# A separate bf16 tile for the shifted ids from which the one-hot operands are made

A Trainium2 kernel in raw Bass, reviewed for correctness before it was run.

## The reference

~~~python
import numpy as np
import jax
import jax.numpy as jnp
def _softmax(x, axis=-1):
    return jax.nn.softmax(x, axis=axis)
def _gelu(x):
    return jax.nn.gelu(x, approximate=True)
def _silu(x):
    return jax.nn.silu(x)
def _sigmoid(x):
    return jax.nn.sigmoid(x)
def _layernorm(x, axis=-1, eps=1e-05):
    m = jnp.mean(x, axis=axis, keepdims=True)
    v = jnp.var(x, axis=axis, keepdims=True)
    return (x - m) / jnp.sqrt(v + eps)
def _scatter_add(tgt, idx, src, axis=0):
    return tgt.at[idx].add(src)
def _segment_sum(src, seg, n):
    return jax.ops.segment_sum(src, seg, n)
kernel_name = 'mk_dlrm_tower_d1_rec_r8_d95882'
def setup_inputs(seed: int=0):
    np.random.seed(seed)
    _w = jnp.asarray
    def _rec_inputs():
        import jax
        import jax.numpy as jnp
        _tk = jax.random.key(seed)
        ids = jnp.stack([jax.random.randint(jax.random.fold_in(_tk, 200 + f), (2048,), 0, v, jnp.int32) for f, v in enumerate([1000, 12500, 1000, 1000, 125000, 1000, 1250, 1250, 1000, 1250, 1000, 12500, 1000, 12500, 1000, 1250, 1250, 1000, 1000, 12500, 1250, 1250, 1250, 12500, 1000, 1250, 1000])], axis=1)
        tbl_0 = 0.05 * jax.random.normal(jax.random.fold_in(_tk, 500 + 0), (1000, 128), jnp.float32)
        tbl_1 = 0.05 * jax.random.normal(jax.random.fold_in(_tk, 500 + 1), (12500, 128), jnp.float32)
        tbl_2 = 0.05 * jax.random.normal(jax.random.fold_in(_tk, 500 + 2), (1000, 128), jnp.float32)
        tbl_3 = 0.05 * jax.random.normal(jax.random.fold_in(_tk, 500 + 3), (1000, 128), jnp.float32)
        tbl_4 = 0.05 * jax.random.normal(jax.random.fold_in(_tk, 500 + 4), (125000, 128), jnp.float32)
        tbl_5 = 0.05 * jax.random.normal(jax.random.fold_in(_tk, 500 + 5), (1000, 128), jnp.float32)
        tbl_6 = 0.05 * jax.random.normal(jax.random.fold_in(_tk, 500 + 6), (1250, 128), jnp.float32)
        tbl_7 = 0.05 * jax.random.normal(jax.random.fold_in(_tk, 500 + 7), (1250, 128), jnp.float32)
        tbl_8 = 0.05 * jax.random.normal(jax.random.fold_in(_tk, 500 + 8), (1000, 128), jnp.float32)
        tbl_9 = 0.05 * jax.random.normal(jax.random.fold_in(_tk, 500 + 9), (1250, 128), jnp.float32)
        tbl_10 = 0.05 * jax.random.normal(jax.random.fold_in(_tk, 500 + 10), (1000, 128), jnp.float32)
        tbl_11 = 0.05 * jax.random.normal(jax.random.fold_in(_tk, 500 + 11), (12500, 128), jnp.float32)
        tbl_12 = 0.05 * jax.random.normal(jax.random.fold_in(_tk, 500 + 12), (1000, 128), jnp.float32)
        tbl_13 = 0.05 * jax.random.normal(jax.random.fold_in(_tk, 500 + 13), (12500, 128), jnp.float32)
        tbl_14 = 0.05 * jax.random.normal(jax.random.fold_in(_tk, 500 + 14), (1000, 128), jnp.float32)
        tbl_15 = 0.05 * jax.random.normal(jax.random.fold_in(_tk, 500 + 15), (1250, 128), jnp.float32)
        tbl_16 = 0.05 * jax.random.normal(jax.random.fold_in(_tk, 500 + 16), (1250, 128), jnp.float32)
        tbl_17 = 0.05 * jax.random.normal(jax.random.fold_in(_tk, 500 + 17), (1000, 128), jnp.float32)
        tbl_18 = 0.05 * jax.random.normal(jax.random.fold_in(_tk, 500 + 18), (1000, 128), jnp.float32)
        tbl_19 = 0.05 * jax.random.normal(jax.random.fold_in(_tk, 500 + 19), (12500, 128), jnp.float32)
        tbl_20 = 0.05 * jax.random.normal(jax.random.fold_in(_tk, 500 + 20), (1250, 128), jnp.float32)
        tbl_21 = 0.05 * jax.random.normal(jax.random.fold_in(_tk, 500 + 21), (1250, 128), jnp.float32)
        tbl_22 = 0.05 * jax.random.normal(jax.random.fold_in(_tk, 500 + 22), (1250, 128), jnp.float32)
        tbl_23 = 0.05 * jax.random.normal(jax.random.fold_in(_tk, 500 + 23), (12500, 128), jnp.float32)
        tbl_24 = 0.05 * jax.random.normal(jax.random.fold_in(_tk, 500 + 24), (1000, 128), jnp.float32)
        tbl_25 = 0.05 * jax.random.normal(jax.random.fold_in(_tk, 500 + 25), (1250, 128), jnp.float32)
        tbl_26 = 0.05 * jax.random.normal(jax.random.fold_in(_tk, 500 + 26), (1000, 128), jnp.float32)
        _rk = jax.random.fold_in(_tk, 7)
        r_bottom_mlp_out = 4.13588e-05 + 0.999923 * jax.random.normal(jax.random.fold_in(_rk, 101), (2048, 128), jnp.float32)
        W_top1 = 0.0405887 * jax.random.normal(jax.random.fold_in(_tk, 801), (607, 512), jnp.float32)
        W_top2 = 0.0441942 * jax.random.normal(jax.random.fold_in(_tk, 802), (512, 256), jnp.float32)
        W_top3 = 0.0625 * jax.random.normal(jax.random.fold_in(_tk, 803), (256, 1), jnp.float32)
        b_top1 = jnp.zeros((512,), jnp.float32)
        b_top2 = jnp.zeros((256,), jnp.float32)
        return (r_bottom_mlp_out, ids, tbl_0, tbl_1, tbl_2, tbl_3, tbl_4, tbl_5, tbl_6, tbl_7, tbl_8, tbl_9, tbl_10, tbl_11, tbl_12, tbl_13, tbl_14, tbl_15, tbl_16, tbl_17, tbl_18, tbl_19, tbl_20, tbl_21, tbl_22, tbl_23, tbl_24, tbl_25, tbl_26, W_top1, b_top1, W_top2, b_top2, W_top3)
    r_bottom_mlp_out, ids, tbl_0, tbl_1, tbl_2, tbl_3, tbl_4, tbl_5, tbl_6, tbl_7, tbl_8, tbl_9, tbl_10, tbl_11, tbl_12, tbl_13, tbl_14, tbl_15, tbl_16, tbl_17, tbl_18, tbl_19, tbl_20, tbl_21, tbl_22, tbl_23, tbl_24, tbl_25, tbl_26, W_top1, b_top1, W_top2, b_top2, W_top3 = _rec_inputs()
    def _L0_rec_setup():
        import jax, jax.numpy as jnp
        import numpy as np
        NUM_FEATURES = 27
        def _tril_indices(F):
            idx = []
            for i in range(F):
                for j in range(i):
                    idx.append(i * F + j)
            return np.asarray(idx, dtype=np.int32)
        TRIL_IDX = _tril_indices(NUM_FEATURES)
        key = jax.random.key(seed)
        k1, k2 = jax.random.split(key)
        B, F, D = (8192, NUM_FEATURES, 128)
        features = jax.random.normal(k1, (B, F, D), dtype=jnp.float32)
        bottom_mlp_out = jax.random.normal(k2, (B, D), dtype=jnp.float32)
        return {'features': features, 'bottom_mlp_out': bottom_mlp_out}
    _L0_rec_all = _L0_rec_setup()
    _L0_rec_in = {k: v for k, v in _L0_rec_all.items() if k in ()}
    del _L0_rec_all
    return {'r_bottom_mlp_out': r_bottom_mlp_out, 'ids': ids, 'tbl_0': tbl_0, 'tbl_1': tbl_1, 'tbl_2': tbl_2, 'tbl_3': tbl_3, 'tbl_4': tbl_4, 'tbl_5': tbl_5, 'tbl_6': tbl_6, 'tbl_7': tbl_7, 'tbl_8': tbl_8, 'tbl_9': tbl_9, 'tbl_10': tbl_10, 'tbl_11': tbl_11, 'tbl_12': tbl_12, 'tbl_13': tbl_13, 'tbl_14': tbl_14, 'tbl_15': tbl_15, 'tbl_16': tbl_16, 'tbl_17': tbl_17, 'tbl_18': tbl_18, 'tbl_19': tbl_19, 'tbl_20': tbl_20, 'tbl_21': tbl_21, 'tbl_22': tbl_22, 'tbl_23': tbl_23, 'tbl_24': tbl_24, 'tbl_25': tbl_25, 'tbl_26': tbl_26, 'W_top1': W_top1, 'b_top1': b_top1, 'W_top2': W_top2, 'b_top2': b_top2, 'W_top3': W_top3}
def reference(r_bottom_mlp_out, ids, tbl_0, tbl_1, tbl_2, tbl_3, tbl_4, tbl_5, tbl_6, tbl_7, tbl_8, tbl_9, tbl_10, tbl_11, tbl_12, tbl_13, tbl_14, tbl_15, tbl_16, tbl_17, tbl_18, tbl_19, tbl_20, tbl_21, tbl_22, tbl_23, tbl_24, tbl_25, tbl_26, W_top1, b_top1, W_top2, b_top2, W_top3):
    import jax
    import jax.numpy as jnp
    def _L0_rec_ref(features, bottom_mlp_out):
        import jax, jax.numpy as jnp
        import numpy as np
        NUM_FEATURES = 27
        def _tril_indices(F):
            idx = []
            for i in range(F):
                for j in range(i):
                    idx.append(i * F + j)
            return np.asarray(idx, dtype=np.int32)
        TRIL_IDX = _tril_indices(NUM_FEATURES)
        B = features.shape[0]
        F = features.shape[1]
        interactions = jnp.einsum('bfd,bgd->bfg', features, features)
        interactions = interactions.reshape(B, F * F)
        x = interactions[:, TRIL_IDX]
        return jnp.concatenate([bottom_mlp_out, x], axis=1)
    e = jnp.stack([tbl_0[ids[:, 0]], tbl_1[ids[:, 1]], tbl_2[ids[:, 2]], tbl_3[ids[:, 3]], tbl_4[ids[:, 4]], tbl_5[ids[:, 5]], tbl_6[ids[:, 6]], tbl_7[ids[:, 7]], tbl_8[ids[:, 8]], tbl_9[ids[:, 9]], tbl_10[ids[:, 10]], tbl_11[ids[:, 11]], tbl_12[ids[:, 12]], tbl_13[ids[:, 13]], tbl_14[ids[:, 14]], tbl_15[ids[:, 15]], tbl_16[ids[:, 16]], tbl_17[ids[:, 17]], tbl_18[ids[:, 18]], tbl_19[ids[:, 19]], tbl_20[ids[:, 20]], tbl_21[ids[:, 21]], tbl_22[ids[:, 22]], tbl_23[ids[:, 23]], tbl_24[ids[:, 24]], tbl_25[ids[:, 25]], tbl_26[ids[:, 26]]], axis=1)
    z = _L0_rec_ref(e, r_bottom_mlp_out)
    z = z.reshape(z.shape[0], -1)
    h = jnp.concatenate([z, r_bottom_mlp_out], axis=1)
    h = jnp.maximum(h @ W_top1 + b_top1, 0.0)
    h = jnp.maximum(h @ W_top2 + b_top2, 0.0)
    y = h @ W_top3
    return y
_drawn_inputs = setup_inputs
def setup_inputs(seed=0):
    import zlib
    import numpy as np
    out = dict(_drawn_inputs(seed))
    spreads = {'b_top1': (0.0, 0.1), 'b_top2': (0.0, 0.1)}
    factors = {'tbl_0': 4.829,
     'tbl_1': 5.058,
     'tbl_2': 4.546,
     'tbl_3': 4.12,
     'tbl_4': 4.782,
     'tbl_5': 4.461,
     'tbl_6': 4.805,
     'tbl_7': 4.137,
     'tbl_8': 4.611,
     'tbl_9': 4.958,
     'tbl_10': 4.334,
     'tbl_11': 4.484,
     'tbl_12': 4.469,
     'tbl_13': 4.413,
     'tbl_14': 4.791,
     'tbl_15': 4.822,
     'tbl_16': 4.761,
     'tbl_17': 4.917,
     'tbl_18': 4.198,
     'tbl_19': 4.321,
     'tbl_20': 4.365,
     'tbl_21': 4.975,
     'tbl_22': 4.643,
     'tbl_23': 5.008,
     'tbl_24': 4.443,
     'tbl_25': 4.963,
     'tbl_26': 4.415}
    for name, (base, spread) in spreads.items():
        noise = np.random.default_rng([zlib.crc32(name.encode()), seed]).standard_normal(out[name].shape)
        drawn = base * np.exp(spread * noise) if base else spread * noise
        out[name] = jnp.asarray(drawn.astype(out[name].dtype))
    for name, factor in factors.items():
        out[name] = (out[name] * factor).astype(out[name].dtype)
    return out
~~~

## The kernel before

This version passed the check below.

Parts that the change does not touch are left out, as marked.

~~~python
import concourse.bass as bass
from concourse import mybir
from contextlib import ExitStack
BATCH, FEATURES, D = 2048, 27, 128
SMALL_VOCAB = 1000
ONEHOT_TABLES = 11
HALF, TILE = 256, 128
HALVES = BATCH // HALF
FIRST, LAST = 0, HALVES - 1
PAD = 32
GROUP = 4
J = HALF // GROUP
PG = FEATURES - 1
PAIRS = FEATURES * PG // 2
CHUNKS = 3
TRIOS = 8
TRIO_AT = tuple(CHUNKS * u * (u + 1) // 2 for u in range(TRIOS + 1))
REST = 17
CHUNK = TRIO_AT[TRIOS] + REST
H1, H2 = 512, 256
HIGH, LOW = 0, 1
def is_half(i, h):
    return isinstance(i, int) and i == h
def slots(vocabs):
    onehot = [f for f in range(FEATURES) if vocabs[f] == SMALL_VOCAB][:ONEHOT_TABLES]
    gathered = [f for f in range(FEATURES) if f not in onehot]
    return gathered, onehot
def rest_reads():
    at = TRIO_AT[TRIOS]
    return [(0, at, PG - 2, 0, 17), (1, at, PG - 2, 17, 25), (1, at + 8, PG - 1, 0, 9), (2, at, PG - 1, 9, 26)]
def pair_of(c, p):
    for u in range(TRIOS):
        if TRIO_AT[u] <= p < TRIO_AT[u + 1]:
            n, r = CHUNKS * u + c, p - TRIO_AT[u]
            return (n, r) if r <= n else None
    for rc, at, n, a, b in rest_reads():
        if rc == c and at <= p < at + b - a:
            return n, a + p - at
def pair_row(order, n, r):
    a, b = max(order[n + 1], order[r]), min(order[n + 1], order[r])
    return D + a * (a - 1) // 2 + b
def dlrm_tower(nc, bottom, ids, ids_onehot, tables, w_bottom_a, w_pairs, w_bottom_b, b1, w2, b2, w3, scratch, out):
    fp32, fp32r, i32 = mybir.dt.float32, mybir.dt.float32r, mybir.dt.int32
    ALU = mybir.AluOpType
    ACT = mybir.ActivationFunctionType
    gathered, onehot = slots([t.shape[0] for t in tables])
    NG, NO = len(gathered), len(onehot)
    VB = 8
    VP = SMALL_VOCAB // VB
    VP_A = VP // 16 * 16
    FQ = 4
    TQ = (NG + FQ - 1) // FQ
    RAWS = 5
    units = [tuple(range(q, min(q + 2, NO))) for q in range(0, NO, 2)]
    VS = 2
    parts = [(n, v0) for n in range(len(units)) for v0 in range(0, VB, VS)]
    ID_SLOTS = 3
    HOT_SLOTS = 4
    assert len(units) == 6 and len(parts) % HOT_SLOTS == 0 and TQ == 4 and VP <= 128
    plan = ([("hot", 0), ("hot", 1), ("tile", 0, 0), ("hot", 2), ("tile", 0, 1), ("hot", 3), ("tile", 0, 2), ("hot", 4),
             ("tile", 0, 3), ("hot", 5)] + [("tile", 1, u) for u in range(TQ)])
    BUILDS = len(plan)
    BUILD_BANKS, GRAM_BANKS = 2, 4
    banks = [use[1] % BUILD_BANKS if use[0] == "hot" else
             BUILD_BANKS + use[2] % GRAM_BANKS if use[1] == 0 else (use[2] + len(units)) % BUILD_BANKS for use in plan]
    def bank_slots(u):
        return range(u * FQ, min((u + 1) * FQ, NG))
    def nth(*use):
        return plan.index(use)
    HOTS = len(parts)
    HOTS_INSIDE = HOTS - len(units)
    def parts_of(n):
        return [a for a in range(HOTS) if parts[a][0] == n]
    def ends_unit(a):
        return a == parts_of(parts[a][0])[-1]
    def inside_before(a):
        return len([b for b in range(a) if not ends_unit(b)])
    EARLY = 2
    JT = TILE // GROUP
    DUO = GROUP // 2
    STRIP = DUO * PAD
    GB = JT // 4
    GRAMS = 4
    GM = STRIP + DUO * FEATURES - 1
    EB = JT // 2
    GR = (GROUP - 1) * PAD + PG
    M1, M2 = H1 // 128, H2 // 128
    PAIR_READS = TRIOS + len(rest_reads())
    DENSE = M1 + M2 + 1
    def use_1(i, m):
        return m
    def use_2(i, m):
        return use_1(i, M1 + m)
    end_chunks = (2, 3, 0, 1)
    def acted(i):
        return (M2 + 1) * (i + 1)
    def use_y(i):
        return use_1(i, M1 + M2)
    ctx = ExitStack()
    with ctx:
        def sb(name, shape, dt):
            return ctx.enter_context(nc.sbuf_tensor(name, shape, dt))
        def sem(name):
            return ctx.enter_context(nc.semaphore(name))
        KIB = 1024
        arena_at = (nc.sbuf_base + 31) // 32 * 32
        arena = sb("arena", [128, 20 * KIB // 4], fp32)
        weight_arena_at = (nc.sbuf_base + 31) // 32 * 32
        weight_arena = sb("weight_arena", [128, 14 * KIB // 4], fp32)
        def in_arena(name, shape, dt, at):
            return nc.alloc_sbuf_tensor_at(name, shape, dt, offset=arena_at + at)
        def in_weight_arena(name, shape, dt, at):
            return nc.alloc_sbuf_tensor_at(name, shape, dt, offset=weight_arena_at + at)
        raw = in_arena("raw", [128, RAWS, VB * D], fp32, 0)
        gram = in_arena("gram", [GM, 2, DUO, PG, JT], fp32, 0)
        gram_end = in_arena("gram_end", [GR, PG, JT], fp32, DUO * PG * JT * 4)
        packed = in_arena("packed", [CHUNKS * JT, GROUP, CHUNK], fp32, 10 * KIB)
        pairX = in_arena("pairX", [CHUNK, 2 * GROUP, CHUNKS, JT], fp32, 13 * KIB)
        h2 = in_arena("h2", [128, M2, HALF], fp32, 16 * KIB)
        y = in_arena("y", [1, HALF], fp32, 18 * KIB)
        w1p_raw = in_weight_arena("w1p_raw", [CHUNK, 3, H1], fp32, 0)
        w1b_raw = in_weight_arena("w1b_raw", [128, H1], fp32, 6 * KIB)
        w1b_more = in_weight_arena("w1b_more", [128, H1], fp32, 12 * KIB)
        id_rows = in_weight_arena("id_rows", [NO, HALF], i32, 0)
        id_rows_f = in_weight_arena("id_rows_f", [NO, HALF], fp32, KIB)
        pairT = in_weight_arena("pairT", [CHUNK, 2, 2 * GROUP, CHUNKS, JT], fp32r, 0)
        h1 = in_weight_arena("h1", [128, M1, HALF], fp32, 6 * KIB)
        embT = sb("embT", [128, HALF, FEATURES], fp32)
        rows = sb("rows", [128, 2, NG * D], fp32)
        idx = sb("idx", [128, BATCH // TILE, FEATURES], i32)
        table = sb("table", [128, NO, 2, VB * D], fp32r)
        id_raw = sb("id_raw", [128, ID_SLOTS, 2, HALF], i32)
        hot = sb("hot", [128, HOT_SLOTS, VS, 2, HALF], fp32r)
        vocab_i = sb("vocab_i", [128, VB], i32)
        vocab = sb("vocab", [128, VB], fp32)
        ident = sb("ident", [128, 128], fp32)
        bot = sb("bot", [128, HALF], fp32)
        botT = sb("botT", [128, 2, HALF], fp32r)
        w1p = sb("w1p", [CHUNK, 2, 3, H1], fp32r)
        w1b = sb("w1b", [128, 2, H1], fp32r)
        w2s = sb("w2s", [128, M1, H2], fp32)
        w3s = sb("w3s", [128, M2], fp32)
        b1s = sb("b1s", [128, M1], fp32)
        b2s = sb("b2s", [128, M2], fp32)
        ps_build = [ctx.enter_context(nc.psum_tensor(f"ps_build{i}", [128, 512], fp32)) for i in range(BUILD_BANKS)]
        ps_gram = [ctx.enter_context(nc.psum_tensor(f"ps_gram{i}", [128, 1024], fp32)) for i in range(2)]
        ps_dense = [ctx.enter_context(nc.psum_tensor(f"ps_dense{i}", [128, 512], fp32)) for i in range(2)]
        consts_made = sem("consts_made")
        weights_in = sem("weights_in")
        idx_in = [sem(f"idx_in{s}") for s in range(2)]
        rows_in = [[sem(f"rows_in{t}_{u}") for u in range(TQ)] for t in range(2)]
        raw_in = [sem(f"raw_in{s}") for s in range(RAWS)]
        id_rows_in = sem("id_rows_in")
        id_rows_made = sem("id_rows_made")
        ids_spread = sem("ids_spread")
        id_in = [sem(f"id_in{s}") for s in range(ID_SLOTS)]
        bot_in = sem("bot_in")
        gram_out = sem("gram_out")
        pairs_in = sem("pairs_in")
        table_high = sem("table_high")
        table_low = sem("table_low")
        w1b_added = sem("w1b_added")
        weights_high = sem("weights_high")
        weights_low = sem("weights_low")
        loads_begun = sem("loads_begun")
        gathers_begun = sem("gathers_begun")
        hot_made = sem("hot_made")
        hot_used = sem("hot_used")
        built = sem("built")
        emb_done = sem("emb_done")
        grammed = [sem(f"grammed{b}") for b in range(2)]
        gram_dve = sem("gram_dve")
        gram_act = sem("gram_act")
        densed = sem("densed")
        bot_high = sem("bot_high")
        bot_low = sem("bot_low")
        pair_high = sem("pair_high")
        pair_low = sem("pair_low")
        h1_made = sem("h1_made")
        dense_act = sem("dense_act")
        laid = sem("laid")
        backed = sem("backed")
        pack_dve = sem("pack_dve")
        pack_act = sem("pack_act")
        dve_step = sem("dve_step")
        id_shifted = sem("id_shifted")
        out_done = sem("out_done")
        WEIGHT_LOADS = 7
        TILE_OUT = 16 * GROUP
        def gram_piece(t, b):
            src = gram_banks[b][0:GM, 0:GB * DUO * PG].rearrange("p (g c) -> p c g", g=GB)
            return gram[:, t].rearrange("p k n j -> p (k n) j")[:, :, b * GB:(b + 1) * GB], src
        def end_piece(b):
            src = gram_banks[2 + b][0:GR, 0:EB * PG].rearrange("p (g n) -> p n g", n=PG)
            return gram_end[:, :, b * EB:(b + 1) * EB], src
        gram_banks = [b[:, h * 512:(h + 1) * 512] for b in ps_gram for h in (0, 1)]
        end_banks = [*ps_dense, gram_banks[2], gram_banks[3], *ps_build, gram_banks[0]]
        laid_banks = [*ps_build, gram_banks[0]]
        back_bank = gram_banks[1]
        def build_at(s):
            return (ps_build + gram_banks)[banks[s]]
        def dense_at(i, w):
            return end_banks[w] if is_half(i, LAST) else ps_dense[w % 2]
        def laid_at(u):
            bank = laid_banks[u // 4]
            return bank[:, u % 4 * 128:(u % 4 + 1) * 128].rearrange("p (k r) -> p k r", k=GROUP)
        def pack_trio(u):
            n = TRIO_AT[u + 1] - TRIO_AT[u]
            return packed[:, :, TRIO_AT[u]:TRIO_AT[u + 1]], laid_at(u)[0:CHUNKS * JT, :, 0:n]
        def pack_rest(s):
            c, at, n, a, b = rest_reads()[s]
            part = slice(c * JT, (c + 1) * JT)
            return packed[part, :, at:at + b - a], laid_at(TRIOS + (n - (PG - 2) != c))[part, :, a:b]
        def pairs_back():
            return back_bank[0:CHUNK, 0:GROUP * CHUNKS * JT].rearrange("p (k c j) -> p k c j", k=GROUP, c=CHUNKS)
        def tile_groups(t):
            return slice(t * GROUP, (t + 1) * GROUP)
        block = ctx.enter_context(nc.Block())
        @block.sync
        def _(sp):
            def load_idx(s, t0, t1):
                src = ids.rearrange("(t p) f -> p t f", p=TILE)
                sp.dma_start(idx[:, t0:t1, :], src[:, t0:t1, :]).then_inc(idx_in[s], 16)
            def load_ids(at, n):
                unit = units[n]
                src = ids_onehot[unit[0]:unit[-1] + 1, bass.ds(at, HALF)]
                s = n % ID_SLOTS
                sp.dma_start(id_raw[:, s, 0:len(unit), :],
                             src.unsqueeze(0).broadcast_to([128, len(unit), HALF])).then_inc(id_in[s], 16)
            def load_id_rows():
                sp.dma_start(id_rows[:, :], ids_onehot[:, 0:HALF]).then_inc(id_rows_in, 16)
            def load_bottom(at):
                sp.dma_start(bot[:, :], bottom[:, bass.ds(at, HALF)]).then_inc(bot_in, 16)
            def load_table(q):
                src = tables[onehot[q]].rearrange("(p v) d -> p (v d)", v=VB)
                sp.dma_start(raw[0:VP_A, q % RAWS, :], src[0:VP_A, :]).then_inc(raw_in[q % RAWS], 16)
                sp.dma_start(raw[VP_A:VP, q % RAWS, :], src[VP_A:VP, :]).then_inc(raw_in[q % RAWS], 16)
            def store(i, at):
                sp.wait_ge(dense_act, acted(i + 1))
                sp.sem_inc(loads_begun, 1)
                sp.dma_start(out[bass.ds(at, HALF), :].rearrange("b o -> o b"), y[:, :]).then_inc(out_done, 16)
            def next_ids(i, m, at, n):
                sp.wait_ge(hot_made, HOTS * i + parts_of(m)[-1] + 1)
                sp.sem_inc(loads_begun, 1)
                load_ids(at, n)
            def next_bottom(i, at):
                sp.wait_ge(bot_low, i)
                sp.sem_inc(loads_begun, 1)
                load_bottom(at)
            def write_gram(i, t):
                sp.wait_ge(gram_dve, GRAMS * i + 2 * (t + 1))
                sp.wait_ge(gram_act, GRAMS * i + 2 * (t + 1))
                sp.sem_inc(loads_begun, 1)
                for k in range(GROUP):
                    row = k // DUO * STRIP + k % DUO * FEATURES
                    src = gram[row:row + PG, t, k % DUO, :, :].rearrange("p n j -> p (n j)")
                    sp.dma_start(scratch[t * GROUP + k, :, :, :].rearrange("r n j -> r (n j)"), src).then_inc(gram_out, 16)
            def read_pairs(i, tiles=2):
                sp.wait_ge(gram_out, TILE_OUT * (2 * i + tiles))
                sp.sem_inc(loads_begun, 1)
                groups = slice(0, tiles * GROUP)
                for u in range(TRIOS):
                    p, n = TRIO_AT[u], TRIO_AT[u + 1] - TRIO_AT[u]
                    src = scratch[groups, 0:n, CHUNKS * u:CHUNKS * (u + 1), :].rearrange("g r n j -> r g (n j)")
                    sp.dma_start(pairX[p:p + n, groups].rearrange("p g c j -> p g (c j)"), src).then_inc(pairs_in, 16)
                for c, p, n, a, b in rest_reads():
                    sp.dma_start(pairX[p:p + b - a, groups, c, :],
                                 scratch[groups, a:b, n, :].rearrange("g r j -> r g j")).then_inc(pairs_in, 16)
            def half(i, at, more=True):
                next_ids(i, 0, at, 3)
                write_gram(i - 1, 1)
                next_ids(i, 1, at, 4)
                read_pairs(i - 1)
                next_ids(i, 2, at, 5)
                if more:
                    next_ids(i, 3, at + HALF, 0)
                next_bottom(i, at)
                if more:
                    next_ids(i, 4, at + HALF, 1)
                    next_ids(i, 5, at + HALF, 2)
                write_gram(i, 0)
                if not more:
                    read_pairs(i, 1)
                store(i - 1, at - HALF)
            load_idx(0, 0, 1)
            load_id_rows()
            load_table(0)
            load_table(1)
            load_table(2)
            load_table(3)
            load_idx(1, 1, BATCH // TILE)
            load_table(4)
            for q in range(RAWS, NO):
                sp.wait_ge(table_low, q - RAWS + 1)
                sp.sem_inc(loads_begun, 1)
                load_table(q)
            load_bottom(0)
            next_ids(0, 3, HALF, 0)
            next_ids(0, 4, HALF, 1)
            next_ids(0, 5, HALF, 2)
            write_gram(0, 0)
            half(1, HALF)
            with sp.Fori(2, LAST) as i:
                half(i, sp.snap(i * HALF))
            half(LAST, LAST * HALF, False)
            store(LAST, LAST * HALF)
            sp.wait_ge(out_done, 16 * HALVES)
        @block.gpsimd
        def _(pool):
            nc.gpsimd.iota(vocab_i[:, :], pattern=[[1, VB]], base=0, channel_multiplier=VB).then_inc(consts_made, 1)
            nc.gpsimd.memset(ident[:, :], 0.0).then_inc(consts_made, 1)
            pool.wait_ge(consts_made, 2)
            nc.gpsimd.affine_select(out=ident[:, :], in_=ident[:, :], compare_op=ALU.not_equal, fill=1.0, base=0,
                                    pattern=[[-1, 128]], channel_multiplier=1).then_inc(consts_made, 1)
            def gather(i, t):
                for u in range(TQ):
                    if i > 0:
                        pool.wait_ge(built, BUILDS * (i - 1) + nth("tile", t, u) + 1)
                    pool.sem_inc(gathers_begun, 1)
                    for s in bank_slots(u):
                        f = gathered[s]
                        nc.gpsimd.indirect_dma_start(
                            rows[:, t, s * D:(s + 1) * D], None, tables[f],
                            bass.IndirectOffsetOnAxis(idx[:, 2 * i + t, f:f + 1], 0)).then_inc(rows_in[t][u], 16)
            pool.wait_ge(idx_in[0], 16)
            gather(0, 0)
            pool.wait_ge(idx_in[1], 16)
            gather(0, 1)
            for i in range(1, HALVES):
                for t in range(2):
                    gather(i, t)
        @block.vector
        def _(dve):
            def low_part(dst, whole, high):
                return nc.vector.tensor_tensor(dst, whole, high.bitcast(fp32), ALU.subtract)
            def split_table(q):
                dve.wait_ge(table_high, q + 1)
                low_part(table[0:VP, q, LOW, :], raw[0:VP, q % RAWS, :], table[0:VP, q, HIGH, :]).then_inc(table_low, 1)
            def make_hot(i, a):
                n, v0 = parts[a]
                w = len(units[n])
                shifted = id_raw[0:VP, n % ID_SLOTS, 0:w, :].bitcast(fp32)
                if v0 == 0:
                    s = n % ID_SLOTS
                    per_half = len(range(s, len(units), ID_SLOTS))
                    if is_half(i, FIRST):
                        dve.wait_ge(ids_spread, n + 1)
                        spread = ps_dense[n % 2][0:VP, 0:w * HALF].rearrange("p (q b) -> p q b", q=w)
                    else:
                        dve.wait_ge(id_in[s], 16 * (per_half * (i - 1) + n // ID_SLOTS + 1))
                        spread = id_raw[0:VP, n % ID_SLOTS, 0:w, :]
                    nc.vector.tensor_scalar(shifted, spread, vocab[0:VP, 0:1], None, ALU.subtract).then_inc(id_shifted, 1)
                    dve.wait_ge(id_shifted, len(units) * i + n + 1)
                if a >= HOT_SLOTS or not is_half(i, FIRST):
                    h, used = (i, a - HOT_SLOTS) if a >= HOT_SLOTS else (i - 1, a - HOT_SLOTS + HOTS)
                    if ends_unit(used):
                        dve.wait_ge(built, BUILDS * h + nth("hot", parts[used][0]) + 1)
                    else:
                        dve.wait_ge(hot_used, HOTS_INSIDE * h + inside_before(used) + 1)
                for v in range(VS):
                    last = nc.vector.tensor_scalar(hot[0:VP, a % HOT_SLOTS, v, 0:w, :], shifted, float(v0 + v), None,
                                                   ALU.is_equal)
                last.then_inc(hot_made, 1)
            def empty_gram(i, t):
                if t == 0 and not is_half(i, FIRST):
                    dve.wait_ge(gram_out, TILE_OUT * 2 * i)
                for n in range(2):
                    dve.wait_ge(grammed[0], GRAMS * i + 2 * t + n + 1)
                    nc.vector.tensor_copy(*gram_piece(t, 2 * n + 0)).then_inc(gram_dve, 1)
            def empty_end():
                dve.wait_ge(grammed[0], GRAMS * LAST + 3)
                nc.vector.tensor_copy(*end_piece(0)).then_inc(gram_dve, 1)
            def bottom_low(i):
                dve.wait_ge(bot_high, i + 1)
                low_part(botT[:, LOW, :], bot[:, :], botT[:, HIGH, :]).then_inc(bot_low, 1)
            def pairs_low(i, t):
                dve.wait_ge(pair_high, 2 * i + t + 1)
                g = tile_groups(t)
                whole = pairs_back() if is_half(i, LAST) and t == 1 else pairX[:, g]
                low_part(pairT[:, LOW, g], whole, pairT[:, HIGH, g]).then_inc(pair_low, 1)
            def pack():
                dve.wait_ge(laid, 1)
                for u in range(0, TRIOS // 2):
                    nc.vector.tensor_copy(*pack_trio(u))
                dve.wait_ge(laid, 3)
                nc.vector.tensor_copy(*pack_rest(1))
                nc.vector.tensor_copy(*pack_rest(2)).then_inc(pack_dve, 1)
            def split_weights(a):
                if a == HOTS - 9:
                    dve.wait_ge(weights_in, 16 * WEIGHT_LOADS)
                    nc.vector.tensor_tensor(w1b_raw[:, :], w1b_raw[:, :], w1b_more[:, :], ALU.add).then_inc(w1b_added, 1)
                if a == HOTS - 6:
                    dve.wait_ge(weights_high, 1)
                    low_part(w1p[:, LOW, :, :], w1p_raw[:, :, :], w1p[:, HIGH, :, :]).then_inc(weights_low, 1)
                if a == HOTS - 2:
                    dve.wait_ge(weights_high, 2)
                    low_part(w1b[:, LOW, :], w1b_raw[:, :], w1b[:, HIGH, :]).then_inc(weights_low, 1)
            def half(i, more=True):
                for a in range(HOT_SLOTS, HOTS):
                    make_hot(i, a)
                    if a == 3 * HOT_SLOTS - 1 and not is_half(i, FIRST + 1):
                        bottom_low(i - 1)
                    if is_half(i, FIRST + 1):
                        split_weights(a)
                if is_half(i, FIRST + 1):
                    bottom_low(FIRST)
                for t in range(2):
                    pairs_low(i - 1, t)
                if more:
                    grams(i)
            def grams(i):
                for t in range(2):
                    empty_gram(i, t)
                    make_hot(i + 1, 2 * t)
                    make_hot(i + 1, 2 * t + 1)
            dve.wait_ge(consts_made, 1)
            nc.vector.tensor_copy(vocab[:, :], vocab_i[:, :]).then_inc(dve_step, 1)
            dve.wait_ge(dve_step, 1)
            dve.wait_ge(id_rows_in, 16)
            nc.vector.tensor_copy(id_rows_f[:, :], id_rows[:, :]).then_inc(id_rows_made, 1)
            for n, unit in enumerate(units):
                ahead = HOT_SLOTS if n == 0 else HOT_SLOTS // 2
                for a in parts_of(n)[0:ahead]:
                    make_hot(FIRST, a)
                for q in unit:
                    split_table(q)
                for a in parts_of(n)[ahead:]:
                    make_hot(FIRST, a)
            grams(FIRST)
            half(1)
            with dve.Fori(2, LAST) as i:
                half(i)
            half(LAST, False)
            empty_gram(LAST, 0)
            bottom_low(LAST)
            empty_end()
            pairs_low(LAST, 0)
            pack()
            pairs_low(LAST, 1)
        @block.scalar
        def _(act):
            def split_table(q):
                act.wait_ge(raw_in[q % RAWS], 32 * (q // RAWS + 1))
                nc.scalar.copy(table[0:VP, q, HIGH, :], raw[0:VP, q % RAWS, :]).then_inc(table_high, 1)
            def load_biases():
                for dst, src in ((w3s[:, :], w3), (b1s[:, :], b1), (b2s[:, :], b2)):
                    nc.scalar.dma_start(dst, src).then_inc(weights_in, 16)
            def load_weights():
                act.wait_ge(built, BUILDS * FIRST + nth("hot", len(units) - 1) + 1)
                for dst, src in ((w1b_raw[:, :], w_bottom_a), (w1b_more[:, :], w_bottom_b),
                                 (w1p_raw[:, :, :], w_pairs.rearrange("(c p) h -> p c h", c=CHUNKS)),
                                 (w2s[:, :, :], w2.rearrange("(c p) h -> p c h", p=128))):
                    nc.scalar.dma_start(dst, src).then_inc(weights_in, 16)
            def split_weights(n):
                if n == 2:
                    act.wait_ge(weights_in, 16 * WEIGHT_LOADS)
                    nc.scalar.copy(w1p[:, HIGH, :, :], w1p_raw[:, :, :]).then_inc(weights_high, 1)
                if n == 3:
                    act.wait_ge(w1b_added, 1)
                    nc.scalar.copy(w1b[:, HIGH, :], w1b_raw[:, :]).then_inc(weights_high, 1)
                if n == 5:
                    act.wait_ge(weights_low, 2)
            def emb_hot(i, p):
                s = nth("hot", p)
                act.wait_ge(built, BUILDS * i + s + 1)
                n = len(units[p])
                src = build_at(s)[:, 0:n * HALF].rearrange("p (q b) -> p b q", q=n)
                f = NG + units[p][0]
                nc.scalar.copy(embT[:, :, f:f + n], src).then_inc(emb_done, 1)
            def emb_tile(i, t, u):
                s = nth("tile", t, u)
                n = len(bank_slots(u))
                act.wait_ge(built, BUILDS * i + s + 1)
                src = build_at(s)[:, 0:n * 128].rearrange("p (f b) -> p b f", f=n)
                nc.scalar.copy(embT[:, t * TILE:(t + 1) * TILE, u * FQ:u * FQ + n], src).then_inc(emb_done, 1)
            def empty_gram(i, t):
                if t == 0 and not is_half(i, FIRST):
                    act.wait_ge(gram_out, TILE_OUT * 2 * i)
                for n in range(2):
                    act.wait_ge(grammed[1], GRAMS * i + 2 * t + n + 1)
                    nc.scalar.copy(*gram_piece(t, 2 * n + 1)).then_inc(gram_act, 1)
            def empty_end():
                act.wait_ge(grammed[1], GRAMS * LAST + 3)
                nc.scalar.copy(*end_piece(1)).then_inc(gram_act, 1)
            def bottom_high(i):
                act.wait_ge(bot_in, 16 * (i + 1))
                nc.scalar.copy(botT[:, HIGH, :], bot[:, :]).then_inc(bot_high, 1)
            def pairs_high(i, t):
                g = tile_groups(t)
                if is_half(i, LAST) and t == 1:
                    act.wait_ge(backed, 1)
                    whole = pairs_back()
                else:
                    act.wait_ge(pairs_in, 16 * PAIR_READS * (i + 1))
                    whole = pairX[:, g]
                nc.scalar.copy(pairT[:, HIGH, g], whole).then_inc(pair_high, 1)
            def pack():
                act.wait_ge(laid, 2)
                for u in range(TRIOS // 2, TRIOS):
                    nc.scalar.copy(*pack_trio(u))
                act.wait_ge(laid, 3)
                nc.scalar.copy(*pack_rest(0))
                nc.scalar.copy(*pack_rest(3)).then_inc(pack_act, 1)
            def layer1(i, m):
                w = use_1(i, m)
                act.wait_ge(densed, DENSE * i + (end_chunks.index(m) if is_half(i, LAST) else w) + 1)
                bank = dense_at(i, w)[:, 0:HALF]
                nc.scalar.activation(h1[:, m, :], bank, ACT.Relu, bias=b1s[:, m:m + 1]).then_inc(h1_made, 1)
            def layer2(i, m):
                w = use_2(i, m)
                act.wait_ge(densed, DENSE * i + w + 1)
                nc.scalar.activation(h2[:, m, :], dense_at(i, w)[:, 0:HALF], ACT.Relu,
                                     bias=b2s[:, m:m + 1]).then_inc(dense_act, 1)
            def layer3(i):
                w = use_y(i)
                act.wait_ge(densed, DENSE * i + w + 1)
                if not is_half(i, FIRST):
                    act.wait_ge(out_done, 16 * i)
                bank = dense_at(i, w)[0:1, 0:HALF]
                nc.scalar.copy(y[:, :].rearrange("p (t j k) -> p t k j", t=2, k=GROUP),
                               bank.rearrange("p (t k j) -> p t k j", t=2, k=GROUP)).then_inc(dense_act, 1)
            def features(i, dense=None):
                for use in plan[0:BUILDS - TQ + EARLY]:
                    if use[0] == "hot":
                        emb_hot(i, use[1])
                        if is_half(i, FIRST + 1):
                            split_weights(use[1])
                    else:
                        emb_tile(i, use[1], use[2])
                    if use == ("hot", 0) and dense is not None:
                        bottom_high(dense)
            def first_tile(i, dense=None):
                if dense is not None:
                    for t in range(2):
                        pairs_high(dense, t)
                empty_gram(i, 0)
            def second_rows(i, dense=None):
                if dense is not None:
                    layer1(dense, 0)
                    layer1(dense, 1)
                emb_tile(i, 1, 2)
                if dense is not None:
# ... lines 543 to 606 left out
        def _(pe):
# ... lines 608 to 628 left out
            def onehot_unit(i, n):
                s = nth("hot", n)
                bank = build_bank(i, s)
                for a in parts_of(n):
# ... lines 633 to 636 left out
                    for q in range(len(units[n])):
                        for v in range(VS):
                            row = (v0 + v) * D
                            for bits in (HIGH, LOW):
                                last = nc.tensor.matmul(bank[:, q * HALF:(q + 1) * HALF],
                                                        table[0:VP, units[n][q], bits, row:row + D],
                                                        hot[0:VP, a % HOT_SLOTS, v, q, :],
                                                        start=(v0 == v == q == bits == 0),
                                                        stop=(v0 == VB - VS and v == VS - 1 and bits == LOW),
                                                        skip_group_check=True)
                    last.then_inc(built if ends_unit(a) else hot_used, 1)
            def spread_ids(n):
# ... lines 649 to 652 left out
                for at, q in enumerate(units[n]):
                    last = nc.tensor.matmul(ps_dense[n % 2][0:VP, at * HALF:(at + 1) * HALF],
                                            ident[0:NO, q:q + 1].broadcast_to([NO, VP]), id_rows_f[:, :],
                                            start=True, stop=True)
                last.then_inc(ids_spread, 1)
# ... lines 658 to 812 left out
def kernel(**inputs):
    import numpy as _np
    import concourse.bacc as _bacc
    from concourse import mybir as _mybir
    from concourse.bass_utils import run_bass_kernel_spmd as _run
    nc = _bacc.Bacc("TRN2", target_bir_lowering=False, num_devices=1, dynamic_dma_scratch_size=4096)
# ... lines 819 to 842 left out
    def operand(name, a):
        a = _np.ascontiguousarray(a)
        arrays[name + "_dram"] = a
        return nc.dram_tensor(name + "_dram", a.shape, _mybir.dt.from_np(a.dtype), kind="ExternalInput").ap()
# ... lines 847 to 849 left out
    args["scratch"] = nc.dram_tensor("gram_dram", (2 * GROUP, PG, PG, TILE // GROUP), _mybir.dt.float32, kind="Internal").ap()
    args["out"] = nc.dram_tensor("y_dram", (BATCH, 1), _mybir.dt.float32, kind="ExternalOutput").ap()
# ... lines 852 to 855 left out
~~~

## The change

The shifted ids, id minus 8 times the partition number, used to overwrite the loaded ids in place as fp32. They now go into their own tile `id_near` in bf16, and the eight comparisons of a unit read that tile. Only differences 0 to 7 matter and these are exact in bf16, so the one-hot result is unchanged. The comparisons read half the bytes, and `id_raw` is only read after its load.

~~~diff
--- before.py
+++ after.py
@@ -39,9 +39,9 @@
 def pair_row(order, n, r):
     a, b = max(order[n + 1], order[r]), min(order[n + 1], order[r])
     return D + a * (a - 1) // 2 + b
 def dlrm_tower(nc, bottom, ids, ids_onehot, tables, w_bottom_a, w_pairs, w_bottom_b, b1, w2, b2, w3, scratch, out):
-    fp32, fp32r, i32 = mybir.dt.float32, mybir.dt.float32r, mybir.dt.int32
+    fp32, fp32r, i32, bf16 = mybir.dt.float32, mybir.dt.float32r, mybir.dt.int32, mybir.dt.bfloat16
     ALU = mybir.AluOpType
     ACT = mybir.ActivationFunctionType
     gathered, onehot = slots([t.shape[0] for t in tables])
     NG, NO = len(gathered), len(onehot)
@@ -129,8 +129,9 @@
         rows = sb("rows", [128, 2, NG * D], fp32)
         idx = sb("idx", [128, BATCH // TILE, FEATURES], i32)
         table = sb("table", [128, NO, 2, VB * D], fp32r)
         id_raw = sb("id_raw", [128, ID_SLOTS, 2, HALF], i32)
+        id_near = sb("id_near", [128, 2, HALF], bf16)
         hot = sb("hot", [128, HOT_SLOTS, VS, 2, HALF], fp32r)
         vocab_i = sb("vocab_i", [128, VB], i32)
         vocab = sb("vocab", [128, VB], fp32)
         ident = sb("ident", [128, 128], fp32)
@@ -338,9 +339,9 @@
                 low_part(table[0:VP, q, LOW, :], raw[0:VP, q % RAWS, :], table[0:VP, q, HIGH, :]).then_inc(table_low, 1)
             def make_hot(i, a):
                 n, v0 = parts[a]
                 w = len(units[n])
-                shifted = id_raw[0:VP, n % ID_SLOTS, 0:w, :].bitcast(fp32)
+                shifted = id_near[0:VP, 0:w, :]
                 if v0 == 0:
                     s = n % ID_SLOTS
                     per_half = len(range(s, len(units), ID_SLOTS))
                     if is_half(i, FIRST):
~~~

## The check

The check is the build for the chip, then a run in the instruction-level simulator with its race detector on. The run must end, and the outputs must be finite and agree with the reference within bounds. The ways it can end:

A. it passes
B. a data race: two accesses to the same memory (SBUF, PSUM or DRAM) that nothing orders, a PSUM bank conflict among them
C. a semaphore race: a wait that different increments can meet, or an increment or clear that is not ordered with a wait and can change what the wait sees
D. deadlock or hang: instructions wait on each other for ever, whether the build finds the cycle, the simulator stops, or the run times out
E. NaN or inf turns up in an output or on the way
F. wrong values: finite, but they differ from the reference by more than the check allows
G. a read of memory that was never written or still holds another tile's data, or an access out of bounds
H. the build refuses the kernel: no space, an operand or instruction that the hardware rules do not allow, or a check of the builder such as low-precision accumulation
I. the chip stops the program with an error

## The review, before the run

**What changed.** `shifted` moves from `id_raw[slot].bitcast(fp32)`, three slots, to `id_near[0:VP, 0:w, :]`, one bf16 buffer shared by all six units and all halves. Waits and increments are untouched.

**Numerics.** The subtraction takes int32 ids (fp32 from PSUM in the first half) and `vocab[p, 0] = 8p`. Results are integers from -992 to 999. bf16 holds integers exactly up to 256 in magnitude, and larger ones round to at least 256 in magnitude. The comparisons use `float(v0 + v)`, which is 0 to 7. No far id can round into that range and no near id moves, so `hot` gets the same ones and zeros.

**Read after write on VectorE.** The Trainium skill (VectorE: DVE Perf Modes) warns that program order does not make this safe on one engine. The subtraction carries `.then_inc(id_shifted, 1)`, and `dve.wait_ge(id_shifted, len(units) * i + n + 1)` precedes the comparisons. There are six increments per half, so the count holds for every trip. The unit's other three parts rely on the same wait.

**Program order of live ranges.** Parts run in order 0 to 23. `grams(i)` makes parts 0 to 3 of half i+1, which are all of unit 0. `half` continues from part 4. In the first half each unit finishes before the next starts. No unit's subtraction falls between another unit's comparisons.

**Write after read: the least trusted place.** Unit n+1's subtraction overwrites `id_near` right after unit n's last two comparisons. No wait proves those reads complete. `id_in` for unit n+1 was triggered by an earlier unit. The `hot_used`/`built` waits come after the subtraction. With the old slots, rewriting the same slot came three units later, behind waits that went through PE or a load.

Both instructions are on VectorE, whose queue is strict FIFO. Unit n's last comparison therefore takes in its inputs before the later subtraction writes. The hazard that the skill page measures is a stale read after a write, not this direction. The danger is a race detector that demands a semaphore here as well. The shown code has no clear earlier same-engine case of this kind to settle it.

**Write after write.** Unit n's write is known complete from its own `id_shifted` wait before unit n+1's write. Safe.

**`id_raw` reuse.** Its only reader is now the subtraction, which completes before the comparisons that raise `hot_made`. `next_ids` waits for `hot_made` of the unit's last part before loading into the slot. Each slot gets two loads per half, which matches `16 * (per_half * (i - 1) + n // ID_SLOTS + 1)`. Safe.

**`ps_dense` in the first half.** The subtraction still reads the spread ids after `ids_spread` and still raises `id_shifted`. Only its destination differs. Safe.

**Uninitialised reads.** Writes and reads cover the same `[0:125, 0:w]`. Unit 5 has w = 1 for both. Safe.

**Space.** The listed tensors come to about 217,400 bytes per partition, the largest being `table` at 90,112. `id_near` adds 1,024, giving about 218,500. With 224 KiB active and a 4,096-byte DMA scratch, about 225,280 remain. It fits. The arena offsets are taken before this allocation and do not move.

**Operand rules.** int32 or fp32 in with bf16 out, then bf16 in with fp32r out, are ordinary converting `tensor_scalar` forms. The pointer scalar stays fp32. All SBUF operands start at partition 0. There is no accumulator output, so a low-precision accumulation check has nothing to refuse. `hot` is still written as fp32r for the matmul.

**Deadlock.** No wait or increment moved, so the wait graph is unchanged.

Chances: A 0.75, B 0.16, C 0.01, D 0.01, E 0.01, F 0.02, G 0.01, H 0.03, I 0.00.

Forecast: A

## The result

The version failed with a data race.

~~~text
RaceCondition: Single-core race (core 0)
WRITE(id_near) without proper synchronization with prior op READ(id_near) which is DVE instruction #11, but this WRITE is only synchronized with DVE instructions through #3.
Prior Instruction I-1273 : DVE TensorScalarPtr out=[dt.float32r@hot_set+3584:[[4096, 125], [1, 512]]] in=[dt.bfloat16@id_near_set:[[512, 125], [1, 512]], 7] op0=AluOpType.is_equal reverse0=False op1=AluOpType.bypass reverse1=False apply_transpose=False is_tensor_scalar_addr=False is_scalar_tensor_tensor=False is_tensor_tensor_scan=False negate_second_output=False  update:S[hot_made]++1
Current Instruction I-1279 : DVE TensorScalarPtr wait:S[ids_spread]>=2 out=[dt.bfloat16@id_near_set:[[512, 125], [1, 512]]] in=[dt.float32@ps_dense1_set:[[512, 125], [1, 512]], dt.float32@vocab_set:[[8, 125], [1, 1]]] op0=AluOpType.subtract reverse0=False op1=AluOpType.bypass reverse1=False apply_transpose=False is_tensor_scalar_addr=False is_scalar_tensor_tensor=False is_tensor_tensor_scan=False negate_second_output=False  update:S[id_shifted]++1
~~~

## The repair

A later version passed the same check. Against the failing version:

~~~diff
--- before.py
+++ after.py
@@ -124,19 +124,19 @@
         id_rows = in_weight_arena("id_rows", [NO, HALF], i32, 0)
         id_rows_f = in_weight_arena("id_rows_f", [NO, HALF], fp32, KIB)
         pairT = in_weight_arena("pairT", [CHUNK, 2, 2 * GROUP, CHUNKS, JT], fp32r, 0)
         h1 = in_weight_arena("h1", [128, M1, HALF], fp32, 6 * KIB)
         embT = sb("embT", [128, HALF, FEATURES], fp32)
         rows = sb("rows", [128, 2, NG * D], fp32)
         idx = sb("idx", [128, BATCH // TILE, FEATURES], i32)
         table = sb("table", [128, NO, 2, VB * D], fp32r)
         id_raw = sb("id_raw", [128, ID_SLOTS, 2, HALF], i32)
-        id_near = sb("id_near", [128, 2, HALF], bf16)
+        id_near = sb("id_near", [128, ID_SLOTS, 2, HALF], bf16)
         hot = sb("hot", [128, HOT_SLOTS, VS, 2, HALF], fp32r)
         vocab_i = sb("vocab_i", [128, VB], i32)
         vocab = sb("vocab", [128, VB], fp32)
         ident = sb("ident", [128, 128], fp32)
         bot = sb("bot", [128, HALF], fp32)
         botT = sb("botT", [128, 2, HALF], fp32r)
         w1p = sb("w1p", [CHUNK, 2, 3, H1], fp32r)
         w1b = sb("w1b", [128, 2, H1], fp32r)
         w2s = sb("w2s", [128, M1, H2], fp32)
@@ -334,19 +334,19 @@
         def _(dve):
             def low_part(dst, whole, high):
                 return nc.vector.tensor_tensor(dst, whole, high.bitcast(fp32), ALU.subtract)
             def split_table(q):
                 dve.wait_ge(table_high, q + 1)
                 low_part(table[0:VP, q, LOW, :], raw[0:VP, q % RAWS, :], table[0:VP, q, HIGH, :]).then_inc(table_low, 1)
             def make_hot(i, a):
                 n, v0 = parts[a]
                 w = len(units[n])
-                shifted = id_near[0:VP, 0:w, :]
+                shifted = id_near[0:VP, n % ID_SLOTS, 0:w, :]
                 if v0 == 0:
                     s = n % ID_SLOTS
                     per_half = len(range(s, len(units), ID_SLOTS))
                     if is_half(i, FIRST):
                         dve.wait_ge(ids_spread, n + 1)
                         spread = ps_dense[n % 2][0:VP, 0:w * HALF].rearrange("p (q b) -> p q b", q=w)
                     else:
                         dve.wait_ge(id_in[s], 16 * (per_half * (i - 1) + n // ID_SLOTS + 1))
                         spread = id_raw[0:VP, n % ID_SLOTS, 0:w, :]
~~~

## Which parts matter

Each of these was run through the same check:

- only the part of the repair at lines 133 to 133 (from `id_near = sb("id_near", [128, 2, HALF], bf16)`) of the failing version: was refused by the build ("AssertionError: tensor_scalar free size mismatch: AP[0] has 1024 elements per partition, AP[1] has 512 elements per partition /   line 853, in kernel: dlrm_tower(nc, **args) /   line 333, in dlrm_tower: @block.vector")
- only the part of the repair at lines 343 to 343 (from `shifted = id_near[0:VP, 0:w, :]`) of the failing version: was refused by the build ("IndexError: too many indices for AP: access pattern is 3-dimensional, but 4 were indexed /   line 853, in kernel: dlrm_tower(nc, **args) /   line 333, in dlrm_tower: @block.vector")

## Why

**The fault.** `id_near = sb("id_near", [128, 2, HALF], bf16)` is one buffer, and `shifted = id_near[0:VP, 0:w, :]` gives that buffer to all six units. The subtraction of unit 1 therefore overwrites the bytes that the comparisons of unit 0 read. No semaphore wait orders that write after those reads.

**The count.** VectorE's first instructions can be numbered from the code.
- The copies into `vocab` and `id_rows_f` are #1 and #2.
- The subtraction of unit 0 is #3, and it raises `id_shifted` to 1.
- Parts 0 to 3 make two comparisons each, so they are #4 to #11.

The prior instruction compares with 7 and writes `hot_set+3584`. With 1,024 elements per slot and 512 per `v`, that is slot 3, `v` = 1. It is the last comparison of part 3, which is #11.

The current instruction waits `S[ids_spread]>=2`, so it is the subtraction of unit 1 in the first half, at `a` = 4. Between the two stand `split_table(0)` and `split_table(1)`, whose `table_high` waits say nothing about VectorE's own progress.

The latest VectorE instruction known to have finished is #3, by the wait `dve.wait_ge(id_shifted, len(units) * i + n + 1)` for unit 0. This is the message's "only synchronized with DVE instructions through #3". The wait on `hot_used` in `make_hot` for `a` = 4 stands after the subtraction, so it comes too late.

**Why the earlier version passed.** It wrote the shifted ids over `id_raw` at slot `n % ID_SLOTS`. Unit 1 wrote slot 1 while unit 0's comparisons read slot 0.

**The repair.** It gives `id_near` `ID_SLOTS` slots and indexes them with `n % ID_SLOTS`. A slot is then rewritten three units later, behind a real wait.
- In the first half, unit 3 writes slot 0 at `a` = 12. Before that, `make_hot` for `a` = 7 waits for `built` of unit 0, because its `used` is 3 and part 3 ends unit 0. TensorE can finish unit 0 only after part 3 has been made. Its own wait for that is not printed and must be among the lines left out. Parts 11 and 15 do the same for units 4 and 5.
- In later halves the `id_in` wait does it. `next_ids` loads the ids for a slot only after `hot_made` has counted the last part of the slot's previous unit.

So the repair orders the accesses; it does not merely silence the checker.

**The two lines.** They are one change. With only the wider tile, `id_near[0:VP, 0:w, :]` spans 2 × 2 × 256 = 1,024 elements against 512, and the build refuses it. With only the new index, the tile has one dimension too few. Neither run reaches the race, so they show only that both lines are needed together.

**What has nothing to do with it.** The message concerns ordering, so the bf16 dtype plays no part; a single fp32 buffer should race alike (not run). The semaphore counts and the `id_raw` loads are untouched.

**Another repair.** One buffer could stay if `dve.wait_ge(hot_made, HOTS * i + a)` stood before the subtraction (not run). It could cost a stall where the subtraction follows the comparisons directly.

**What is not settled.** The checker stopped at the first pair, so it is not shown which later handovers between units would also be reported.

## On a chip

Harm on a chip is not shown and looks unlikely here: VectorE's queue is in order, and two long `split_table` subtractions stand between the last read and the overwrite in the reported pair. The Trainium skill page "VectorE: DVE Perf Modes" measures stale reads after a write without a semaphore, but it measures no overwrite of bytes that an earlier instruction reads, and in later units the overwrite can follow the comparisons directly.

## The review in hindsight

The review named the exact place and then chose another letter. It wrote "No wait proves those reads complete", which is already the condition for a data race in this check.

The step that went wrong is "Both instructions are on VectorE, whose queue is strict FIFO. Unit n's last comparison therefore takes in its inputs before the later subtraction writes." No run refutes this as a statement about the chip. The error was to let it decide the forecast, as if the detector credited program order on one engine, although the review named "a race detector that demands a semaphore here as well" as the danger. It also said "The shown code has no clear earlier same-engine case of this kind to settle it."

That sentence is not shown to be wrong, but the code gave two pointers. The subtraction and its first comparison are both VectorE instructions, and the code still puts a wait on `id_shifted` between them, so program order is not counted as completion there. The old `n % ID_SLOTS` index kept every rewrite behind a `built` or `id_in` wait, as the review itself observed, and the change dropped it. Counting instructions from #1 to #11 would have shown #3 as the last proven one. The checks of numerics, space, `id_raw` reuse and `id_shifted` agree with the message and with the repair's pass.

## What to carry to other kernels

When a change moves a result out of a rotating buffer into a new tile, check whether the new tile needs the same rotation, and find the wait that orders each overwrite after the last read. In a kernel with hand-written semaphores, this race detector did not count program order on VectorE as an order, even for an overwrite after a read. Count which of the engine's own instructions its earlier waits prove finished, and remember that a wait placed after the overwriting instruction does not protect it.
